# Causal masking of the row-maximum scores rebuilt from two half-width matmuls, with new constant tables, a longer TensorE warm-up and a Pool drain

A Trainium2 kernel in raw Bass, reviewed for correctness before it was run.

## The reference

~~~python
import numpy as np
import jax
import jax.numpy as jnp
def _softmax(x, axis=-1):
    return jax.nn.softmax(x, axis=axis)
def _gelu(x):
    return jax.nn.gelu(x, approximate=True)
def _silu(x):
    return jax.nn.silu(x)
def _sigmoid(x):
    return jax.nn.sigmoid(x)
def _layernorm(x, axis=-1, eps=1e-05):
    m = jnp.mean(x, axis=axis, keepdims=True)
    v = jnp.var(x, axis=axis, keepdims=True)
    return (x - m) / jnp.sqrt(v + eps)
def _scatter_add(tgt, idx, src, axis=0):
    return tgt.at[idx].add(src)
def _segment_sum(src, seg, n):
    return jax.ops.segment_sum(src, seg, n)
kernel_name = 'mk_decoder_postln_d1_seqx_r4_2d93b8'
def setup_inputs(seed: int=0):
    np.random.seed(seed)
    _w = jnp.asarray
    def _rec_inputs():
        import jax
        import jax.numpy as jnp
        _rk = jax.random.key(seed)
        x = -0.0002928 + 1 * jax.random.normal(jax.random.fold_in(_rk, 1), (4, 1024, 256), jnp.float32)
        _lenS = 1024 - jax.random.randint(jax.random.fold_in(_rk, 7), (4,), 0, max(1, 1024 // 4) + 1, jnp.int32)
        _lenS2 = 64 - jax.random.randint(jax.random.fold_in(_rk, 8), (4,), 0, max(1, 64 // 4) + 1, jnp.int32)
        _ctx_1024P = jax.random.normal(jax.random.fold_in(_rk, 11), (4, 16, 256), jnp.float32)
        _ctx_1024c = jax.random.dirichlet(jax.random.fold_in(_rk, 511), 0.3 * jnp.ones((16,), jnp.float32), (4, 64))
        _ctx_1024t = jnp.einsum('bsk,bkd->bsd', _ctx_1024c, _ctx_1024P)
        _ctx_1024t = _ctx_1024t * jax.lax.rsqrt(jnp.mean(jnp.square(_ctx_1024t)) + 1e-12) * 0.953939
        ctx_1024 = -1.39393e-06 + 0.999914 * (_ctx_1024t + 0.3 * jax.random.normal(jax.random.fold_in(_rk, 611), (4, 64, 256), jnp.float32))
        _validS = jnp.arange(1024)[None, :] < _lenS[:, None]
        _validS2 = jnp.arange(64)[None, :] < _lenS2[:, None]
        _causal = jnp.tril(jnp.ones((1024, 1024), dtype=bool))
        mask_1x1xSxS2_bk1 = jnp.broadcast_to(_validS2[0:1, None, None, :], (1, 1, 1024, 64))
        return (x, ctx_1024, mask_1x1xSxS2_bk1)
    x, ctx_1024, mask_1x1xSxS2_bk1 = _rec_inputs()
    def _L0_attn_setup():
        import jax, jax.numpy as jnp
        import numpy as np
        B, T, C, H = (4, 512, 256, 16)
        INIT_STD = 0.02
        key = jax.random.key(seed)
        ks = jax.random.split(key, 9)
        x = jax.random.normal(ks[0], (B, T, C), dtype=jnp.float32)
        def dense(kw):
            return jax.random.normal(kw, (C, C), dtype=jnp.float32) * INIT_STD
        return {'x': x, 'Wq': dense(ks[1]), 'bq': jnp.zeros((C,), jnp.float32), 'Wk': dense(ks[2]), 'bk': jnp.zeros((C,), jnp.float32), 'Wv': dense(ks[3]), 'bv': jnp.zeros((C,), jnp.float32), 'Wo': dense(ks[4]), 'bo': jnp.zeros((C,), jnp.float32)}
    _L0_attn_all = _L0_attn_setup()
    _L0_attn_in = {k: v for k, v in _L0_attn_all.items() if k in ('Wq', 'bq', 'Wk', 'bk', 'Wv', 'bv', 'Wo', 'bo')}
    del _L0_attn_all
    def _L0_xattn_setup():
        import jax, jax.numpy as jnp
        import numpy as np
        D_MODEL = 256
        N_HEADS = 16
        D_K = D_MODEL // N_HEADS
        B, S = (2, 512)
        key = jax.random.key(seed)
        ks = jax.random.split(key, 8)
        scale = 1.0 / np.sqrt(D_MODEL)
        inp = {'query': jax.random.normal(ks[0], (B, S, D_MODEL), dtype=jnp.float32), 'key': jax.random.normal(ks[1], (B, S, D_MODEL), dtype=jnp.float32), 'value': jax.random.normal(ks[2], (B, S, D_MODEL), dtype=jnp.float32), 'mask': jnp.triu(jnp.ones((1, 1, S, S), dtype=bool), k=1), 'w_q': jax.random.normal(ks[3], (D_MODEL, D_MODEL), dtype=jnp.float32) * scale, 'w_k': jax.random.normal(ks[4], (D_MODEL, D_MODEL), dtype=jnp.float32) * scale, 'w_v': jax.random.normal(ks[5], (D_MODEL, D_MODEL), dtype=jnp.float32) * scale, 'w_o': jax.random.normal(ks[6], (D_MODEL, D_MODEL), dtype=jnp.float32) * scale}
        return inp
    _L0_xattn_all = _L0_xattn_setup()
    _L0_xattn_in = {k: v for k, v in _L0_xattn_all.items() if k in ('w_q', 'w_k', 'w_v', 'w_o')}
    del _L0_xattn_all
    def _L0_ffn_setup():
        import jax, jax.numpy as jnp
        import numpy as np
        HIDDEN = 256
        INNER = 1024
        def _weight_quant(w):
            scale = 1.0 / jnp.clip(jnp.mean(jnp.abs(w)), 1e-05)
            wq = jnp.clip(jnp.round(w * scale), -1.0, 1.0) / scale
            return w + jax.lax.stop_gradient(wq - w)
        def _act_quant(x):
            scale = 127.0 / jnp.clip(jnp.max(jnp.abs(x), axis=-1, keepdims=True), 1e-05)
            xq = jnp.clip(jnp.round(x * scale), -128.0, 127.0) / scale
            return x + jax.lax.stop_gradient(xq - x)
        def _bitlinear(x, w):
            return jnp.einsum('bsi,oi->bso', _act_quant(x), _weight_quant(w))
        key = jax.random.key(seed)
        k0, k1, k2, k3 = jax.random.split(key, 4)
        x = jax.random.normal(k0, (4, 512, HIDDEN), dtype=jnp.float32)
        w_gate = jax.random.normal(k1, (INNER, HIDDEN), dtype=jnp.float32) / np.sqrt(HIDDEN)
        w_up = jax.random.normal(k2, (INNER, HIDDEN), dtype=jnp.float32) / np.sqrt(HIDDEN)
        w_down = jax.random.normal(k3, (HIDDEN, INNER), dtype=jnp.float32) / np.sqrt(INNER)
        return {'x': x, 'w_gate': w_gate, 'w_up': w_up, 'w_down': w_down}
    _L0_ffn_all = _L0_ffn_setup()
    _L0_ffn_in = {k: v for k, v in _L0_ffn_all.items() if k in ('w_gate', 'w_up', 'w_down')}
    del _L0_ffn_all
    return {'x': x, 'ctx_1024': ctx_1024, 'mask_1x1xSxS2_bk1': mask_1x1xSxS2_bk1, 'L0_attn_Wq': _L0_attn_in['Wq'], 'L0_attn_bq': _L0_attn_in['bq'], 'L0_attn_Wk': _L0_attn_in['Wk'], 'L0_attn_bk': _L0_attn_in['bk'], 'L0_attn_Wv': _L0_attn_in['Wv'], 'L0_attn_bv': _L0_attn_in['bv'], 'L0_attn_Wo': _L0_attn_in['Wo'], 'L0_attn_bo': _L0_attn_in['bo'], 'L0_xattn_w_q': _L0_xattn_in['w_q'], 'L0_xattn_w_k': _L0_xattn_in['w_k'], 'L0_xattn_w_v': _L0_xattn_in['w_v'], 'L0_xattn_w_o': _L0_xattn_in['w_o'], 'L0_ffn_w_gate': _L0_ffn_in['w_gate'], 'L0_ffn_w_up': _L0_ffn_in['w_up'], 'L0_ffn_w_down': _L0_ffn_in['w_down']}
def reference(x, ctx_1024, mask_1x1xSxS2_bk1, L0_attn_Wq, L0_attn_bq, L0_attn_Wk, L0_attn_bk, L0_attn_Wv, L0_attn_bv, L0_attn_Wo, L0_attn_bo, L0_xattn_w_q, L0_xattn_w_k, L0_xattn_w_v, L0_xattn_w_o, L0_ffn_w_gate, L0_ffn_w_up, L0_ffn_w_down):
    import jax
    import jax.numpy as jnp
    def _L0_attn_ref(x, Wq, bq, Wk, bk, Wv, bv, Wo, bo):
        import jax, jax.numpy as jnp
        import numpy as np
        B, T, C, H = (4, 512, 256, 16)
        INIT_STD = 0.02
        b, t, c = x.shape
        hd = c // H
        def split_heads(y):
            return jnp.transpose(y.reshape(b, t, H, hd), (0, 2, 1, 3))
        q = split_heads(x @ Wq + bq)
        k = split_heads(x @ Wk + bk)
        v = split_heads(x @ Wv + bv)
        scale = 1.0 / jnp.sqrt(jnp.float32(hd))
        att = jnp.einsum('bhqd,bhkd->bhqk', q, k) * scale
        mask = jnp.tril(jnp.ones((t, t), dtype=bool))[None, None]
        att = jnp.where(mask, att, jnp.float32(-jnp.inf))
        att = jax.nn.softmax(att, axis=-1)
        y = jnp.einsum('bhqk,bhkd->bhqd', att, v)
        y = jnp.transpose(y, (0, 2, 1, 3)).reshape(b, t, c)
        return y @ Wo + bo
    def _L0_xattn_ref(query, key, value, mask, w_q, w_k, w_v, w_o):
        import jax, jax.numpy as jnp
        import numpy as np
        D_MODEL = 256
        N_HEADS = 16
        D_K = D_MODEL // N_HEADS
        B, S = (2, 512)
        def split_heads(x, w):
            y = jnp.einsum('bsd,ed->bse', x, w)
            return y.reshape(x.shape[0], x.shape[1], N_HEADS, D_K).transpose(0, 2, 1, 3)
        Q = split_heads(query, w_q)
        K = split_heads(key, w_k)
        V = split_heads(value, w_v)
        scores = jnp.einsum('bhqd,bhkd->bhqk', Q, K) / jnp.sqrt(jnp.float32(D_K))
        scores = jnp.where(mask, jnp.float32(-1000000000.0), scores)
        attn = jax.nn.softmax(scores, axis=-1)
        out = jnp.einsum('bhqk,bhkd->bhqd', attn, V)
        out = out.transpose(0, 2, 1, 3).reshape(query.shape[0], query.shape[1], D_MODEL)
        return jnp.einsum('bsd,ed->bse', out, w_o)
    def _L0_ffn_ref(x, w_gate, w_up, w_down):
        import jax, jax.numpy as jnp
        import numpy as np
        HIDDEN = 256
        INNER = 1024
        def _weight_quant(w):
            scale = 1.0 / jnp.clip(jnp.mean(jnp.abs(w)), 1e-05)
            wq = jnp.clip(jnp.round(w * scale), -1.0, 1.0) / scale
            return w + jax.lax.stop_gradient(wq - w)
        def _act_quant(x):
            scale = 127.0 / jnp.clip(jnp.max(jnp.abs(x), axis=-1, keepdims=True), 1e-05)
            xq = jnp.clip(jnp.round(x * scale), -128.0, 127.0) / scale
            return x + jax.lax.stop_gradient(xq - x)
        def _bitlinear(x, w):
            return jnp.einsum('bsi,oi->bso', _act_quant(x), _weight_quant(w))
        gate = jax.nn.silu(_bitlinear(x, w_gate))
        up = _bitlinear(x, w_up)
        return _bitlinear(gate * up, w_down)
    x = _layernorm(x + _L0_attn_ref(x, L0_attn_Wq, L0_attn_bq, L0_attn_Wk, L0_attn_bk, L0_attn_Wv, L0_attn_bv, L0_attn_Wo, L0_attn_bo), axis=-1)
    x = _layernorm(x + _L0_xattn_ref(x, ctx_1024, ctx_1024, mask_1x1xSxS2_bk1, L0_xattn_w_q, L0_xattn_w_k, L0_xattn_w_v, L0_xattn_w_o), axis=-1)
    x = _layernorm(x + _L0_ffn_ref(x, L0_ffn_w_gate, L0_ffn_w_up, L0_ffn_w_down), axis=-1)
    return x
_drawn_inputs = setup_inputs
def setup_inputs(seed=0):
    import zlib
    import numpy as np
    out = dict(_drawn_inputs(seed))
    spreads = {'L0_attn_bq': (0.0, 0.8),
     'L0_attn_bk': (0.0, 0.8),
     'L0_attn_bv': (0.0, 0.28),
     'L0_attn_bo': (0.0, 0.1)}
    factors = {'L0_attn_Wq': 8.0, 'L0_attn_Wk': 8.0, 'L0_attn_Wv': 6.827}
    for name, (base, spread) in spreads.items():
        noise = np.random.default_rng([zlib.crc32(name.encode()), seed]).standard_normal(out[name].shape)
        drawn = base * np.exp(spread * noise) if base else spread * noise
        out[name] = jnp.asarray(drawn.astype(out[name].dtype))
    for name, factor in factors.items():
        out[name] = (out[name] * factor).astype(out[name].dtype)
    return out
~~~

## The kernel before

This version passed the check below.

Parts that the change does not touch are left out, as marked.

~~~python
from collections import Counter, namedtuple
from contextlib import ExitStack
import concourse.bass as bass
from concourse import mybir
F32 = mybir.dt.float32
BF16 = mybir.dt.bfloat16
U8 = mybir.dt.uint8
ALU = mybir.AluOpType
ACT = mybir.ActivationFunctionType
AX = mybir.AxisListType
P = 128
BANK = 512
NBANK = 8
EPS = 1e-5
QMIN = 1e-5
QMAX = 127.0
ROUND = 1.5 * 2.0 ** 23
NEG = -1e30
OFF = -2.0 ** 100
Q_PART = [0, 0, 1, 1, 0, 2]
K_PART = [0, 1, 0, 1, 2, 0]
MAIN = 4
SUM_BANK = 7
SCORE2_PAIR = 4
GROUP_ORDER = [(0, 0), (0, 1), (1, 0), (1, 1), (0, 2), (0, 3), (1, 2), (1, 3)]
LAST_ORDER = [(0, 0), (0, 1), (1, 0), (0, 2), (0, 3), (1, 1), (1, 2), (1, 3)]
PARTS, LAST_PARTS = [(0, 4), (4, 4)], [(0, 4), (4, 2), (6, 2)]
ORDER = (
# ... lines 29 to 67 left out
class Unit:
    def __init__(self, kind, b, idx, taker=None):
        self.kind, self.b, self.idx, self.taker = kind, b, idx, taker
        self.banks, self.before, self.ready, self.taken, self.nth = [], [], 0, 0, 0
    @property
    def bank(self):
        return self.banks[0]
def decoder_layer(nc, x, x_cols, ctx_cols, mask_cols, Wq, bq, Wk, bk, Wv, bv, Wo, bo, Xq, Xk, Xv, Xo, Wgate, Wup, Wdown, out):
    NB, T, C = x.shape
    TK = mask_cols.shape[0] // 2
    H = 16
    D = C // H
    F = Wgate.shape[1]
    TB, CC, FC = T // P, C // P, F // P
    HG = 4
    NG = H // HG
    GE = NG // 2
    HC = P // D
    QC = T // BANK
    TH = BANK // P
    FH = F // BANK
    HALF = P // 2
    SH = len(Q_PART) - MAIN
    DV = 32
    DA = D + 1
    SCALE = float(D) ** -0.5
    WCOUNT = 1.0 / (F * C)
    PROBS = 3 * HG * BANK
    SLOTS = 4
    MOVED_MAIN, MOVED_REST = 16 * MAIN, 16 * (len(Q_PART) - MAIN)
    QUARTERS = 4
    BY_POOL = 0
    def first_mover(g, n):
        return "pool" if n % 2 == BY_POOL else ("sp", "act")[g % 2]
    assert P % D == 0 and T == 2 * BANK and 2 * TK == P and MAIN * D == HALF and SH < MAIN and C == 2 * P and F == 2 * BANK
    pieces = [(t, e, h) for e in range(CC) for h in range(QC) for t in range(2)]
    NP = len(pieces)
    PE_ = NP // CC
    assert PE_ == SLOTS
    steps, begin, after, diag_count = [], [], [], []
    for b in range(NB):
# ... lines 109 to 114 left out
        NS = len(steps[b])
        begin.append({(s[1], s[0]): n for n, s in enumerate(steps[b]) if s[5]})
        after.append({(s[1], s[0]): n + 1 for n, s in enumerate(steps[b]) if s[6]})
        diag_count.append([sum(s[4] for s in steps[b][:n + 1]) for n in range(NS)])
    probs_at, probs_over, kept, at = {}, {}, [], 0
    for b in range(NB):
        for n, s in enumerate(steps[b]):
            size = HG * (BANK - s[3])
            at = at if at + size <= PROBS else 0
            probs_at[b, n] = at
            probs_over[b, n] = max((j for j, (p, q) in enumerate(kept) if p < at + size and at < q), default=None)
            kept.append((at, at + size))
            at += size
    max_units = {0: [], 1: []}
    for qb in range(TB):
# ... lines 130 to 132 left out
        if c > 0:
            max_units[c] += [(qb, 0, BANK, [p], False) for p in range(HG // 2)]
        max_units[c] += [(qb, k0, w - k0, list(range(p, p + n)), True) for p in range(0, HG // 2, n)]
    def maxima(b, c, g):
        return [Unit("max", b, (c, g, i), "dve") for i in range(len(max_units[c]))]
# ... lines 138 to 147 left out
    def part_of(b, t):
        return max(r for r, (first, n) in enumerate(parts(b)) if first <= t)
    def part_tiles(b, r):
        return range(parts(b)[r][0], sum(parts(b)[r]))
# ... lines 152 to 155 left out
    def banks_of(u):
        n = 2 if u.kind == "score2" else 1
        return [k + i for k in u.banks for i in range(n)]
    def post(b, r):
        ts, m = part_tiles(b, r), share(b, r)
# ... lines 161 to 196 left out
    for b in range(NB):
        for n, (g, c, kb, off, diag, begins, ends) in enumerate(steps[b]):
            chains["a"] += [Unit("scores", b, (n, 0)), Unit("scores", b, (n, 1))] + ([Unit("causal", b, n)] if diag else [])
            chains["o"] += [Unit("pv", b, n)] + ([Unit("o_copy", b, n), Unit("turn", b, (c, g), "dve")] if ends else [])
        for c, g in GROUP_ORDER if b < NB - 1 else LAST_ORDER:
# ... lines 202 to 215 left out
    for name in ORDER:
        if name.isdigit():
            order[-1].banks.append(int(name))
        else:
            order.append(next(turns[name]))
# ... lines 221 to 224 left out
    for u in order:
# ... lines 226 to 236 left out
        if u.kind == "scores" or u.taker:
            banks = banks_of(u)
            u.before = [owner[k] for k in banks if k in owner]
            owner.update((k, u) for k in banks)
        if u.taker:
            if u.kind == "max":
                count["max"] += 1
                u.ready = u.taken = count["max"]
                c, g, i = u.idx
                left[u.b, c, g] = left.get((u.b, c, g), len(max_units[c])) - 1
                if left[u.b, c, g] == 0:
                    shift_of[u.b, c, g] = count["shift"]
                    count["shift"] += 1
            else:
                count["unit"] += 1
                count[u.taker] += 1
                u.ready, u.taken = count["unit"], count[u.taker]
    def half(b, c):
        return b * QC + c
    def diagonals(b, n):
        return b * diag_count[b][-1] + diag_count[b][n]
    x_v = x.rearrange("b (t p) c -> b p t c", p=P)
    xT_v = x_cols.rearrange("b (d p) t -> b p d t", p=P)
    ctxT_v = ctx_cols.rearrange("b (d p) k -> b p d k", p=P)
    out_v = out.rearrange("b (t p) c -> b p t c", p=P)
    with ExitStack() as st:
        def sb(name, shape, dt=F32):
            return st.enter_context(nc.sbuf_tensor(name, shape, dt))
        wq, wk, wv, wo = (sb(f"w_{n}", [P, CC, C]) for n in "qkvo")
        xw = [sb(f"xw_{n}", [P, CC, C]) for n in "qkvo"]
        gateT, upT = sb("gateT", [P, CC, F], BF16), sb("upT", [P, CC, F], BF16)
        downT = sb("downT", [P, FC, C], BF16)
        bq_c, bk_c, bqs_c = sb("bq_c", [P, CC]), sb("bk_c", [P, CC]), sb("bqs_c", [P, CC])
        bv_b, bo_b = sb("bv_b", [P, C]), sb("bo_b", [P, C])
        ident, ident_h = sb("ident", [P, P]), sb("ident_h", [P, P], BF16)
        ones, ones_h = sb("ones", [P, P]), sb("ones_h", [P, P], BF16)
        pick_h, causal = sb("pick_h", [P, P + HALF], BF16), sb("causal", [P, P], BF16)
        maskT = sb("maskT", [TK + H, T], BF16)
        off_pick = sb("off_pick", [TK + H, H, TK], BF16)
        headmask, oddmask = sb("headmask", [P, HC]), sb("oddmask", [P, 2])
        half_c = sb("half_c", [P, TH])
        round_c, unround_c = sb("round_c", [P, 1]), sb("unround_c", [P, 1])
        wsum, wmean, wscale = sb("wsum", [P, 3]), sb("wmean", [P, 3]), sb("wscale", [P, 3])
        wdq = sb("wdq", [P, 3])
        xt = sb("xt", [P, TB, C])
        y = sb("y", [P, TB, C])
        xT = sb("xT", [P, QC, CC, BANK])
        ctxT = sb("ctxT", [P, CC, P])
        k2 = sb("k2", [P, CC, 2, TK])
        q_mask, k_mask = sb("q_mask", [P, 2, T], BF16), sb("k_mask", [P, CC, 2, HG, TK], BF16)
        four = [slice(0, TK), slice(TK, P)]
        v2 = sb("v2", [P, H // 2, DV])
        q_stack, k_stack = sb("q_stack", [P, 2, QC, H // 2, BANK], BF16), sb("k_stack", [P, 2, H // 2, T], BF16)
        v_aug = sb("v_aug", [P, TB, H * DA + DV - DA])
        probs = sb("probs", [P, PROBS])
        o_sb = sb("o_sb", [P, 2, BANK])
        shift = sb("shift", [P, QC, NG, 2, HG * TH])
        shift_h, shiftT = sb("shift_h", [P, 2, 32], BF16), sb("shiftT", [P, 2, 32], BF16)
        rden = sb("rden", [P, 2, HG * TH])
        shift2 = sb("shift2", [P, TB, H], BF16)
        stats, mv = sb("stats", [P, TB, 6]), sb("mv", [P, TB, 2])
        veps, rstd, mean_off = sb("veps", [P, TB]), sb("rstd", [P, TB]), sb("mean_off", [P, TB])
        amax, qs = sb("amax", [P, TB]), sb("qs", [P, TB])
        dq_g, dq_u = sb("dq_g", [P, TB]), sb("dq_u", [P, TB])
        amax2, qs2, dq_d = sb("amax2", [P, TB]), sb("qs2", [P, TB]), sb("dq_d", [P, TB])
        full = sb("full", [P, 2, BANK])
# ... lines 303 to 327 left out
        def room_of(u):
# ... lines 329 to 333 left out
            return late_room if is_late(u.b, r) else main_room
        def columns(b, r, base):
            first, n = parts(b)[r]
            return slice((first - base) * P, (first - base + n) * P)
        def parity(u):
            return u.idx[0] // share(u.b, u.idx[1]) % 2
# ... lines 340 to 344 left out
        ps = st.enter_context(nc.psum_tensor("ps", [P, NBANK, BANK], F32))
# ... lines 346 to 348 left out
        def pair(u):
            lower, upper = u.banks
            return ps[:, lower:upper + 1:upper - lower, :]
        def bank_h(k):
            return ps[:, k, :].bitcast(BF16)
        def sem(name):
            return st.enter_context(nc.semaphore(name))
# ... lines 356 to 416 left out
        def move_piece(engine, g, n, main, rest):
            t, _, h = pieces[n]
            rows, heads = slice(g % GE * P // GE, (g % GE + 1) * P // GE), slice(g * HG // 2, (g + 1) * HG // 2)
            for j, i in enumerate((K_PART, Q_PART)[t]):
                at, part = slice(j % MAIN, P, MAIN), j // MAIN
                dst = (k_stack[at, part, heads, h * BANK:(h + 1) * BANK], q_stack[at, part, h, heads, :])[t]
                engine.dma_start(dst, pieces_sb[n % SLOTS][rows, i, :]).then_inc((main, rest)[part][g][n % SLOTS], 16)
        @block.sync
        def _(sp):
# ... lines 426 to 431 left out
            def load_shift(b, c, g):
                m = shift_of[b, c, g]
                sp.wait_ge(shift_turned, m + 1)
                row = q_stack[SH:P:HALF, 1, c, g * HG // 2:(g + 1) * HG // 2, :].rearrange("j h (t i q) -> j i (h t) q", i=HG, q=P // HG)
                for i in range(HG):
                    sp.dma_start(row[:, i], shiftT[i * 32:i * 32 + HG * TH, m % 2, :]).then_inc(shift_loaded[m % 2], 16)
# ... lines 438 to 449 left out
            sp.wait_ge(keys_zeroed, 1)
            sp.dma_start(k_stack[SH:P:HALF, 1, :, :].rearrange("j h t -> j (h t)"), ones_h[:]).then_inc(ones_moved, 16)
            for u in order:
                if u.kind == "move":
# ... lines 454 to 475 left out
                    if u.b > 0:
                        sp.wait_ge(stored, 16 * (half(u.b - 1, u.idx) + 1))
                    elif u.idx == 0:
                        sp.wait_ge(tern_cast, 3)
                    sp.dma_start(xt[:, u.idx * TH:(u.idx + 1) * TH, :],
                                 x_v[u.b, :, u.idx * TH:(u.idx + 1) * TH, :]).then_inc(res_loaded[u.idx], 16)
                if u.kind == "store":
                    wait_normed(sp, u.b, u.idx, 2)
                    ts = slice(parts(u.b)[u.idx][0], sum(parts(u.b)[u.idx]))
                    sp.dma_start(out_v[u.b, :, ts, :], xt[:, ts, :]).then_inc(stored, 16)
            sp.wait_ge(stored, 16 * sum(len(parts(b)) for b in range(NB)))
        @block.gpsimd
        def _(pool):
            n_const, n_means = [0], [0]
            def made(ins):
                n_const[0] += 1
                ins.then_inc(pool_ready, 1)
                pool.wait_ge(pool_ready, n_const[0])
            for t in (ident, ident_h):
                made(pool.memset(t[:], 0.0))
                made(pool.affine_select(out=t[:], in_=t[:], compare_op=ALU.not_equal, fill=1.0, base=0,
                                        pattern=[[-1, P]], channel_multiplier=1))
            made(pool.memset(round_c[:], ROUND))
            made(pool.memset(unround_c[:], -ROUND))
            made(pool.memset(ones[:], 1.0))
            made(pool.memset(ones_h[:], 1.0))
            made(pool.memset(pick_h[:], 0.0))
            made(pool.memset(causal[:], 0.0))
            for rows in four:
                made(pool.affine_select(out=pick_h[rows], in_=pick_h[rows], compare_op=ALU.not_equal, fill=1.0, base=HALF,
                                        pattern=[[-1, P + HALF]], channel_multiplier=1))
                made(pool.affine_select(out=causal[rows], in_=causal[rows], compare_op=ALU.is_ge, fill=NEG, base=0,
                                        pattern=[[-1, P]], channel_multiplier=1))
            made(pool.memset(shift_h[:], 0.0))
            made(pool.memset(q_stack[:, 1, :, :, :].rearrange("p c h q -> p (c h q)").bitcast(F32), 0.0))
            pool.memset(v2[:], 1.0).then_inc(consts_ready, 1)
            pool.wait_ge(keys_zeroed, 1)
            def make_masks():
                made(pool.memset(off_pick[:], 0.0))
                made(pool.affine_select(out=off_pick[0:TK], in_=off_pick[0:TK], compare_op=ALU.not_equal, fill=OFF, base=0,
                                        pattern=[[0, H], [-1, TK]], channel_multiplier=1))
                made(pool.affine_select(out=off_pick[TK:TK + H], in_=off_pick[TK:TK + H], compare_op=ALU.not_equal, fill=1.0,
                                        base=0, pattern=[[-1, H], [0, TK]], channel_multiplier=1))
                made(pool.memset(headmask[:], 1.0))
                made(pool.affine_select(out=headmask[:], in_=headmask[:], compare_op=ALU.is_ge, fill=0.0, base=0,
                                        pattern=[[-D, HC]], channel_multiplier=1))
                made(pool.affine_select(out=headmask[:], in_=headmask[:], compare_op=ALU.is_ge, fill=0.0, base=D - 1,
                                        pattern=[[D, HC]], channel_multiplier=-1))
                for j in range(2):
                    rows = k_mask[four[1 - j], :, j, :, :].rearrange("p e h k -> p e (h k)")
                    made(pool.memset(rows, 0.0))
                    for e in range(CC):
                        rows = k_mask[four[1 - j], e, j, :, :]
                        made(pool.affine_select(out=rows, in_=rows, compare_op=ALU.not_equal, fill=OFF, base=0,
                                                pattern=[[0, HG], [-1, TK]], channel_multiplier=1))
                pool.memset(half_c[:], -0.5).then_inc(masks_ready, 1)
                pool.wait_ge(masks_ready, 1)
            def split(b, n):
                m, src, dst = b * NP + n, full[:, n % 2, :], pieces_sb[n % SLOTS]
                if n >= SLOTS:
                    slot_left(pool, b, 0, n % SLOTS)
                else:
                    slot_left(pool, b - 1, CC - 1, n % SLOTS)
                if (b, n) == (1, 0):
                    pool.wait_ge(low_ready, NP)
                pool.wait_ge(act_taken, find["kq", b, n].taken)
                pool.tensor_copy(dst[:, 0, :], src).then_inc(high_ready, 1)
                pool.wait_ge(high_ready, m + 1)
                pool.tensor_tensor(src, src, dst[:, 0, :], ALU.subtract).then_inc(rest_ready, 1)
                pool.wait_ge(rest_ready, m + 1)
                pool.tensor_copy(dst[:, 1, :], src).then_inc(mid_ready, 1)
                pool.wait_ge(mid_ready, m + 1)
                pool.tensor_tensor(dst[:, 2, :], src, dst[:, 1, :], ALU.subtract).then_inc(low_ready, 1)
            for u in order:
                if u.kind == "move" and u.b == 0:
                    g, h = u.idx
                    for n in [n for n in pieces_of(g, h) if first_mover(g, n) == "pool"]:
                        pool.wait_ge(low_ready, n + 1)
                        move_piece(pool, g, n, first_main, first_rest)
                    if (g, h) == (1, 1):
                        make_masks()
                if u.kind == "tern":
                    n = u.idx
                    pool.wait_ge(tern_ready, n + 1)
                    pool.tensor_scalar((gateT, upT, downT)[n][:].rearrange("p c n -> p (c n)"), raw[n], -ROUND, 1.0, ALU.add, ALU.mult
                                       ).then_inc(tern_cast, 1)
                if u.kind == "causal":
                    pool.wait_ge(probs_ready, 2 * pv_order(u.b, u.idx))
                    blk = probs_of(u.b, u.idx)[:, :, 0:P]
                    pool.affine_select(out=blk, in_=blk, compare_op=ALU.is_ge, fill=0.0, base=0,
                                       pattern=[[0, HG], [1, P]], channel_multiplier=-1).then_inc(probs_masked, 1)
                if u.kind == "bias":
                    pool.wait_ge(wo_loaded, 32)
                    pool.wait_ge(res_loaded[u.idx], 16 * (u.b + 1))
                    for t in tiles(u.idx):
                        pool.tensor_tensor(xt[:, t, :], xt[:, t, :], bo_b[:], ALU.add).then_inc(biased, 1)
                if u.kind == "split" and u.b > 0:
                    split(u.b, u.idx)
                if u.kind == "qcast":
                    e, r = u.idx
                    R, at = late_room if is_late(u.b, r) else main_room, columns(u.b, r, 0)
                    last = sum(parts(u.b)[r]) - 1
                    pool.wait_ge(act_taken, find["q2", u.b, (e // share(u.b, r) * share(u.b, r), r)].taken)
                    if e > 0:
                        pool.wait_ge(unit_ready, find["max2", u.b, (last, e - 1)].ready)
                    elif u.b > 0:
                        pool.wait_ge(unit_ready, find["max2", u.b - 1, (last, CC - 1)].ready)
                    pool.drain()
                    for j, rows in enumerate(four):
                        ins = pool.tensor_copy(q_mask[rows, j, at], R.q2T[rows, e, here(u)])
                    ins.then_inc(q_cast, 1)
# ... lines 587 to 593 left out
                if u.kind == "scales":
                    ts = slice(parts(u.b)[u.idx][0], sum(parts(u.b)[u.idx]))
                    pool.wait_ge(x_scaled, find["quantum", u.b, u.idx].nth + 1)
                    pool.wait_ge(wscale_ready, 1)
# ... lines 598 to 609 left out
                if u.kind == "apply":
# ... lines 611 to 613 left out
                    else:
                        pool.wait_ge(stats_ready, find["stats", u.b, u.idx].nth + 1)
                        of, n_means[0] = slice(ts[0], ts[-1] + 1), n_means[0] + 1
                        pool.tensor_scalar(mean_off[:, of], mv[:, of, 0], -1.0, 1.0, ALU.mult, ALU.mult)
                        pool.tensor_scalar(veps[:, of], mv[:, of, 1], EPS, 1.0, ALU.add, ALU.mult).then_inc(means_ready, 1)
# ... lines 619 to 627 left out
        def _(pe):
            def free(u):
                for o in u.before:
# ... lines 631 to 636 left out
                    else:
                        pe.wait_ge(dve_taken, o.taken)
            def stir(u, n):
                for i in range(n):
                    pe.transpose(ps[:, u.bank, 0:P], ident[:], ident[:])
            def turn(u, src):
                for i, tile in enumerate(src):
                    for s, rows in enumerate(four):
                        mm = pe.transpose(ps[:, u.banks[s], i * HALF:(i + 1) * HALF], tile[rows], ident[rows, rows])
                return mm
            def turn_h(u, src):
                for i, tile in enumerate(src):
                    for s, rows in enumerate(four):
                        mm = pe.transpose(bank_h(u.banks[s])[:, i * HALF:(i + 1) * HALF], tile[rows], ident_h[rows, rows])
                return mm
            def turn_sums(u, src):
                for i, tile in enumerate(src):
                    for s, rows in enumerate((four[0], slice(HALF, P - DV + DA))):
                        n = rows.stop - rows.start
                        mm = pe.transpose(ps[:, u.banks[s], i * HALF:i * HALF + n], tile[rows], ident[rows, rows])
                return mm
            def turn_part(u, src):
                return turn(u, [src(t)[:, d * P:(d + 1) * P] for d in range(CC) for t in part_tiles(u.b, u.idx[1])])
            def tokens(u, w, src):
                for i in range(2):
                    for d in range(CC):
                        mm = pe.matmul(ps[:, u.bank, i * C:(i + 1) * C], src[:, d, i * P:(i + 1) * P], w[:, d, :],
                                       start=(d == 0), stop=(d == CC - 1))
                return mm
            def make(u):
                kind, k, b, R = u.kind, u.bank, u.b, room_of(u)
                free(u)
                if kind == "kq":
                    t, e, h = pieces[u.idx]
                    if b == 0 and u.idx == 0:
                        stir(u, 15)
                    if b == 0 and u.idx < 2:
                        pe.wait_ge(kq_loaded[1 - t], 16)
                    pe.wait_ge(x_loaded[h], 16 * (b + 1))
                    for d in range(CC):
                        mm = pe.matmul(ps[:, k, :], (wk, wq)[t][:, d, e * P:(e + 1) * P],
                                       xT[:, h, d, :], start=(d == 0), stop=(d == CC - 1))
                elif kind == "v":
                    if b == 0 and u.idx == 0:
                        pe.wait_ge(v_loaded, 32)
                    mm = tokens(u, wv, xT[:, u.idx // TH, :, u.idx % TH * P:(u.idx % TH + 2) * P])
                elif kind == "wsum":
                    pe.wait_ge(wsum_ready, 3)
                    mm = pe.matmul(ps[:, k, 0:3], ones[:], wsum[:], start=True, stop=True)
                elif kind == "k2":
                    pe.wait_ge(ctx_loaded, 16 * (b + 1))
                    if b == 0:
                        pe.wait_ge(xw_loaded[1], 16)
                    for d in range(CC):
                        mm = pe.matmul(ps[:, k, 0:TK], xw[1][:, d, u.idx * P:(u.idx + 1) * P], ctxT[:, d, 0:TK],
                                       start=(d == 0), stop=(d == CC - 1))
                elif kind == "v2":
                    if b == 0:
                        pe.wait_ge(xw_loaded[2], 16)
                    for d in range(CC):
                        mm = pe.matmul(ps[:, k, 0:C], ctxT[:, d, :], xw[2][:, d, :], start=(d == 0), stop=(d == CC - 1))
                elif kind == "turn":
                    c, g = u.idx
                    m = o_order(b, c, g)
                    pe.wait_ge(o_copied, m)
# ... lines 702 to 724 left out
                elif kind == "max2":
# ... lines 726 to 732 left out
                    for j in range(2):
                        mm = pe.matmul(ps[:, k, j * HG * TK:(j + 1) * HG * TK], q_mask[:, j, t * P:(t + 1) * P],
                                       k_mask[:, e, j, :, :].rearrange("p h k -> p (h k)"), start=True, stop=True)
                elif kind == "max2T":
                    ts = part_tiles(b, u.idx)
                    pe.wait_ge(dve_taken, find["max2", b, (ts[-1], CC - 1)].taken)
                    for i, t in enumerate(ts):
                        mm = pe.transpose(bank_h(k)[TK:TK + H, i * P:(i + 1) * P], shift2[:, t, :], ident_h[:])
                elif kind == "score2":
# ... lines 742 to 745 left out
                    for j in range(SCORE2_PAIR):
                        p = p0 + j
                        pe.matmul(at[j], off_pick[:, 2 * p:2 * p + 2, :].rearrange("p h k -> p (h k)"), maskT[:, columns(b, r, 0)],
                                  start=True, stop=False)
                    for j in range(SCORE2_PAIR):
                        e, i = 2 * (p0 + j) // HC, 2 * (p0 + j) % HC
                        rows = slice(i * D, (i + 2) * D)
                        mm = pe.matmul(at[j], k2[rows, e, :, :].rearrange("p j k -> p (j k)"), R.q2T[rows, e, here(u)],
                                       start=False, stop=True)
                elif kind == "pv2":
                    g0, r = u.idx
# ... lines 757 to 760 left out
                    for s in range(m):
                        for i in range(HG):
                            for j in range(2):
                                p, rows = 2 * g0 + s * HG + i, slice(j * TK, (j + 1) * TK)
                                mm = pe.matmul(ps[DV * i:DV * (i + 1), u.banks[j], s * w:(s + 1) * w], v2[rows, p, :],
                                               R.p2[rows, p % R.p2.shape[1], here(u)], start=True, stop=True)
                elif kind == "turn2":
                    n, r = u.idx
# ... lines 769 to 796 left out
                                       start=(d == 0), stop=(d == CC - 1))
                elif kind == "hT":
                    t = u.idx[0]
                    pe.wait_ge(hid_cast, find["hcast", b, t].nth + 1)
                    src = whole(R, t)
                    mm = turn_h(u, [src[:, f * P:(f + 1) * P] for f in range(FC)])
                elif kind == "down":
                    pe.wait_ge(act_taken, find["hT", b, (u.idx, 0)].taken)
                    if b == 0:
                        pe.wait_ge(tern_cast, 3)
                    for f in range(FC):
                        mm = pe.matmul(ps[:, k, 0:C], R.hT[:, u.idx % R.hT.shape[1], f, :], downT[:, f, :],
                                       start=(f == 0), stop=(f == FC - 1))
                mm.then_inc(unit_ready, 1)
            def max_unit(u):
                c, g, i = u.idx
                qb, k0, w, pairs, diag = max_units[c][i]
                free(u)
                if (u.b, i) == (0, 0):
                    pe.wait_ge(consts_ready, 1)
                if i == 0:
                    for n in (2 * c, 2 * c + 1):
                        wait_main(pe, u.b, g, n)
                for j, p in enumerate(pairs):
                    h, end = g * HG // 2 + p, (j + 1) * w
                    for s, rows in enumerate(four):
                        mm = pe.matmul(ps[:, u.banks[s], end - w:end], q_stack[rows, 0, c, h, qb % TH * P:(qb % TH + 1) * P],
                                       k_stack[rows, 0, h, k0:k0 + w], start=True, stop=not diag)
                    if diag:
                        for s, rows in enumerate(four):
                            pe.matmul(ps[:, u.banks[s], end - P:end], pick_h[rows, HALF:P + HALF], causal[rows, :],
                                      start=False, stop=False)
                        for s, rows in enumerate(four):
                            mm = pe.matmul(ps[:, u.banks[s], end - HALF:end], pick_h[rows, 0:P], causal[rows, 0:HALF],
                                           start=False, stop=True)
                mm.then_inc(max_scores, 1)
            def scores(u):
                b, (n, pair) = u.b, u.idx
                g, c, kb, off, diag, first, last = steps[b][n]
                free(u)
                if first and pair == 0:
                    s = shift_of[b, c, g]
                    pe.wait_ge(shift_loaded[s % 2], 16 * HG * (s // 2 + 1))
                if (b, n, pair) == (0, 0, 0):
                    pe.wait_ge(ones_moved, 16)
                if first and pair == 0:
                    for j in (2 * c, 2 * c + 1):
                        wait_rest(pe, b, g, j)
                h = g * HG // 2 + pair
                for part in range(2):
                    for i, rows in enumerate(four):
                        mm = pe.matmul(ps[:, u.banks[i], 0:BANK - off], k_stack[rows, part, h, kb * P:(kb + 1) * P],
                                       q_stack[rows, part, c, h, off:BANK], start=(part == 0), stop=(part == 1))
                mm.then_inc(scores_ready, 1)
            def outputs(b, n):
                g, c, kb, off, diag, first, last = steps[b][n]
                pe.wait_ge(probs_ready, 2 * pv_order(b, n))
                pe.wait_ge(dve_taken, find["v", b, kb // 2 * 2].taken)
                if diag:
                    pe.wait_ge(probs_masked, diagonals(b, n))
                m = o_order(b, c, g)
                if first and m > 1:
                    pe.wait_ge(o_copied, m - 1)
                for i in range(HG):
# ... lines 861 to 877 left out
        def _(act):
            def take_turned(dst, src):
                if dst.shape[2] == BANK:
                    rows = dst.rearrange("p d q -> p (d q)").rearrange("p (n s q) -> p s n q", s=2, q=HALF)
                    return act.activation(rows, src.rearrange("p s (n q) -> p s n q", q=HALF), ACT.Copy)
                for s in range(2):
                    ins = act.activation(dst.rearrange("p d (i s q) -> p s d i q", s=2, q=HALF)[:, s],
                                         src[:, s].rearrange("p (d i q) -> p d i q", d=CC, q=HALF), ACT.Copy)
                return ins
            def several(u, buffer):
# ... lines 888 to 890 left out
            def take(u):
# ... lines 892 to 911 left out
                elif kind == "score2":
# ... lines 913 to 916 left out
                    w = BANK // share(b, r)
                    for k in u.banks:
                        ins = act.activation(R.p2[:, at:at + 2, here(u)], ps[:, k:k + 2, 0:w], ACT.Exp)
                        at += 2
# ... lines 921 to 1010 left out
        def _(dve):
# ... lines 1012 to 1020 left out
            def normalise(u, dst, m):
                n = divided[0]
                divided[0] += 1
                o = pair(u)[:, :, 0:TH * HALF].rearrange("p s (n h d) -> p s n h d", h=2, d=DV)
                r = rden[:, n % 2, :].rearrange("p (s n h) -> p s n h", s=2, h=2)
                dve.reciprocal(r, o[:, :, :, :, D]).then_inc(rden_ready, 1)
# ... lines 1027 to 1035 left out
            def take(u):
# ... lines 1037 to 1045 left out
                elif kind == "k2":
                    if (b, u.idx) == (0, 0):
                        dve.wait_ge(masks_ready, 1)
                        link(dve.tensor_reduce(oddmask[:], headmask[:].rearrange("p (n j) -> p j n", j=2), AX.X, ALU.max))
                    for j, rows in enumerate(four):
                        dve.tensor_tensor(k_mask[rows, u.idx, j, :, :], ps[rows, k, 0:TK].unsqueeze(1).broadcast_to([TK, HG, TK]),
                                          headmask[rows, j * HG:(j + 1) * HG].unsqueeze(2).broadcast_to([TK, HG, TK]), ALU.mult)
# ... lines 1053 to 1065 left out
                elif kind == "max2":
                    t, e = u.idx
                    ins = dve.tensor_reduce(shift2[:, t, e * HC:(e + 1) * HC],
                                            ps[:, k, :].rearrange("p (h k) -> p h k", k=TK), AX.X, ALU.max, negate=True)
                elif kind == "max2T":
                    at = columns(b, u.idx, 0)
                    ins = dve.tensor_copy(maskT[TK:TK + H, at], bank_h(k)[TK:TK + H, 0:at.stop - at.start])
                elif kind == "turn":
                    c, g = u.idx
                    if b > 0:
                        dve.wait_ge(unit_ready, find["yT", b - 1, (0, c)].ready)
                    heads = slice(g * HG * D, (g + 1) * HG * D)
                    ins = normalise(u, y[:, c * TH:(c + 1) * TH, heads].rearrange("p i (h d) -> p i h d", d=D), 1)
                elif kind == "turn2":
# ... lines 1080 to 1124 left out
            def quantise(b, r):
                ts = slice(parts(b)[r][0], sum(parts(b)[r]))
                wait_normed(dve, b, r, 1)
                link(dve.tensor_reduce(amax[:, ts], xt[:, ts, :], AX.X, ALU.max, apply_absolute_value=True))
                link(dve.reciprocal(qs[:, ts], amax[:, ts]))
                dve.tensor_scalar(qs[:, ts], qs[:, ts], 1.0 / QMIN, QMAX, ALU.min, ALU.mult).then_inc(x_scaled, 1)
            def hidden_quantum(u):
                b, t = u.b, u.idx
                dve.wait_ge(dve_taken, find["up", b, (t, FH - 1)].taken)
                link(dve.tensor_reduce(amax2[:, t:t + 1], room_of(u).hid[:, t % TH, :], AX.X, ALU.max, apply_absolute_value=True))
                link(dve.reciprocal(qs2[:, t:t + 1], amax2[:, t:t + 1]))
                dve.tensor_scalar(qs2[:, t:t + 1], qs2[:, t:t + 1], 1.0 / QMIN, QMAX, ALU.min, ALU.mult
                                  ).then_inc(hid_scaled, 1)
            def take_max(u):
# ... lines 1139 to 1144 left out
                dve.tensor_reduce(to[:, :, pairs[0]:pairs[-1] + 1, qb % TH],
                                  pair(u)[:, :, 0:len(pairs) * w].rearrange("p j (h w) -> p j h w", w=w),
                                  AX.X, ALU.max, negate=True).then_inc(max_taken, 1)
                if i == len(max_units[c]) - 1:
                    dve.wait_ge(max_taken, u.taken)
# ... lines 1150 to 1161 left out
            for u in order:
                if u.kind == "v" and (u.b, u.idx) == (0, 0):
                    dve.wait_ge(v_loaded, 32)
                if u.kind == "maskin":
                    dve.wait_ge(mask_loaded, 16)
                    for dst, rows in ((maskT[four[0], :], four[0]), (q_mask[four[0], 1, :], four[0]), (q_mask[four[1], 0, :], four[1])):
                        ins = dve.tensor_copy(dst, mask_raw[rows, :])
                    ins.then_inc(mask_ready, 1)
# ... lines 1170 to 1192 left out
def kernel(**inputs):
# ... lines 1194 to 1213 left out
    for name in ("w_gate", "w_up", "w_down"):
        data[name] = np.asarray(inputs[f"L0_ffn_{name}"]).T
    nc = bacc.Bacc("TRN2", target_bir_lowering=False, num_devices=1, dynamic_dma_scratch_size=4096)
    arrays, args = {}, []
    for name, a in data.items():
        a = np.ascontiguousarray(a)
        arrays[f"in_{name}"] = a
        args.append(nc.dram_tensor(f"in_{name}", a.shape, mybir.dt.from_np(a.dtype), kind="ExternalInput").ap())
    args.append(nc.dram_tensor("out_x", x.shape, F32, kind="ExternalOutput").ap())
# ... lines 1223 to 1226 left out
~~~

## The change

The row-maximum pass adds the causal mask to the diagonal 128 by 128 block through small matmuls against constant tables. The new tables let each 64-key half of the block be masked by one 64-column matmul per row half, where the first of the two previous matmuls streamed 128 columns. Row 63 of the triangle is all zeros, so it is reused to carry a full row of NEG that blocks keys 64 to 127 for queries 0 to 63. TensorE also gets 25 warm-up transposes where it had 15, and Pool drains after building the later masks.

~~~diff
--- before.py
+++ after.py
@@ -269,9 +269,9 @@
         bq_c, bk_c, bqs_c = sb("bq_c", [P, CC]), sb("bk_c", [P, CC]), sb("bqs_c", [P, CC])
         bv_b, bo_b = sb("bv_b", [P, C]), sb("bo_b", [P, C])
         ident, ident_h = sb("ident", [P, P]), sb("ident_h", [P, P], BF16)
         ones, ones_h = sb("ones", [P, P]), sb("ones_h", [P, P], BF16)
-        pick_h, causal = sb("pick_h", [P, P + HALF], BF16), sb("causal", [P, P], BF16)
+        pick_h, causal = sb("pick_h", [P, 2 * P], BF16), sb("causal", [P, P], BF16)
         maskT = sb("maskT", [TK + H, T], BF16)
         off_pick = sb("off_pick", [TK + H, H, TK], BF16)
         headmask, oddmask = sb("headmask", [P, HC]), sb("oddmask", [P, 2])
         half_c = sb("half_c", [P, TH])
@@ -501,12 +501,20 @@
             made(pool.memset(ones_h[:], 1.0))
             made(pool.memset(pick_h[:], 0.0))
             made(pool.memset(causal[:], 0.0))
             for rows in four:
-                made(pool.affine_select(out=pick_h[rows], in_=pick_h[rows], compare_op=ALU.not_equal, fill=1.0, base=HALF,
-                                        pattern=[[-1, P + HALF]], channel_multiplier=1))
+                made(pool.affine_select(out=pick_h[rows], in_=pick_h[rows], compare_op=ALU.not_equal, fill=1.0, base=0,
+                                        pattern=[[-1, 2 * P]], channel_multiplier=1))
+                made(pool.affine_select(out=pick_h[rows], in_=pick_h[rows], compare_op=ALU.not_equal, fill=1.0, base=P + HALF,
+                                        pattern=[[-1, 2 * P]], channel_multiplier=1))
+                made(pool.affine_select(out=pick_h[rows, P + HALF:2 * P], in_=pick_h[rows, P + HALF:2 * P], compare_op=ALU.not_equal,
+                                        fill=0.0, base=1 - HALF, pattern=[[0, HALF]], channel_multiplier=1))
+                made(pool.affine_select(out=pick_h[rows, P:P + HALF], in_=pick_h[rows, P:P + HALF], compare_op=ALU.not_equal,
+                                        fill=1.0, base=1 - HALF, pattern=[[0, HALF]], channel_multiplier=1))
                 made(pool.affine_select(out=causal[rows], in_=causal[rows], compare_op=ALU.is_ge, fill=NEG, base=0,
-                                        pattern=[[-1, P]], channel_multiplier=1))
+                                        pattern=[[0, 2], [-1, HALF]], channel_multiplier=1))
+                made(pool.affine_select(out=causal[rows, HALF:P], in_=causal[rows, HALF:P], compare_op=ALU.not_equal, fill=NEG,
+                                        base=1 - HALF, pattern=[[0, HALF]], channel_multiplier=1))
             made(pool.memset(shift_h[:], 0.0))
             made(pool.memset(q_stack[:, 1, :, :, :].rearrange("p c h q -> p (c h q)").bitcast(F32), 0.0))
             pool.memset(v2[:], 1.0).then_inc(consts_ready, 1)
             pool.wait_ge(keys_zeroed, 1)
@@ -553,8 +561,9 @@
                         pool.wait_ge(low_ready, n + 1)
                         move_piece(pool, g, n, first_main, first_rest)
                     if (g, h) == (1, 1):
                         make_masks()
+                        pool.drain()
                 if u.kind == "tern":
                     n = u.idx
                     pool.wait_ge(tern_ready, n + 1)
                     pool.tensor_scalar((gateT, upT, downT)[n][:].rearrange("p c n -> p (c n)"), raw[n], -ROUND, 1.0, ALU.add, ALU.mult
@@ -668,9 +677,9 @@
                 free(u)
                 if kind == "kq":
                     t, e, h = pieces[u.idx]
                     if b == 0 and u.idx == 0:
-                        stir(u, 15)
+                        stir(u, 25)
                     if b == 0 and u.idx < 2:
                         pe.wait_ge(kq_loaded[1 - t], 16)
                     pe.wait_ge(x_loaded[h], 16 * (b + 1))
                     for d in range(CC):
@@ -822,14 +831,13 @@
                     for s, rows in enumerate(four):
                         mm = pe.matmul(ps[:, u.banks[s], end - w:end], q_stack[rows, 0, c, h, qb % TH * P:(qb % TH + 1) * P],
                                        k_stack[rows, 0, h, k0:k0 + w], start=True, stop=not diag)
                     if diag:
-                        for s, rows in enumerate(four):
-                            pe.matmul(ps[:, u.banks[s], end - P:end], pick_h[rows, HALF:P + HALF], causal[rows, :],
-                                      start=False, stop=False)
-                        for s, rows in enumerate(four):
-                            mm = pe.matmul(ps[:, u.banks[s], end - HALF:end], pick_h[rows, 0:P], causal[rows, 0:HALF],
-                                           start=False, stop=True)
+                        for part in range(2):
+                            at, keys = slice(part * P, (part + 1) * P), slice(part * HALF, (part + 1) * HALF)
+                            for s, rows in enumerate(four):
+                                mm = pe.matmul(ps[:, u.banks[s], end - P + part * HALF:end - HALF + part * HALF], pick_h[rows, at],
+                                               causal[rows, keys], start=False, stop=part == 1)
                 mm.then_inc(max_scores, 1)
             def scores(u):
                 b, (n, pair) = u.b, u.idx
                 g, c, kb, off, diag, first, last = steps[b][n]
~~~

## The check

The check is the build for the chip, then a run in the instruction-level simulator with its race detector on. The run must end, and the outputs must be finite and agree with the reference within bounds. The ways it can end:

A. it passes
B. a data race: two accesses to the same memory (SBUF, PSUM or DRAM) that nothing orders, a PSUM bank conflict among them
C. a semaphore race: a wait that different increments can meet, or an increment or clear that is not ordered with a wait and can change what the wait sees
D. deadlock or hang: instructions wait on each other for ever, whether the build finds the cycle, the simulator stops, or the run times out
E. NaN or inf turns up in an output or on the way
F. wrong values: finite, but they differ from the reference by more than the check allows
G. a read of memory that was never written or still holds another tile's data, or an access out of bounds
H. the build refuses the kernel: no space, an operand or instruction that the hardware rules do not allow, or a check of the builder such as low-precision accumulation
I. the chip stops the program with an error

## The review, before the run

**Mask values, the riskiest arithmetic.** Let p be the row within a 64-partition half. The earlier tables already relied on this counting, because both halves used the same `base=HALF`.

- The first two selects set `pick_h[p, p]` and `pick_h[p, 192+p]` to 1.
- The third has `base=1 - HALF`, so its value is p-63 and it fires only at p=63. It clears columns 192:256 of that row.
- The fourth sets columns 128:192 of row 63 to 1.
- `causal` with `pattern=[[0, 2], [-1, HALF]]` becomes two copies of the same triangle, NEG where key index jj > p. Row 63 is all zeros in both copies, and the last select then makes `causal[63, 64:128]` all NEG.

Part 0 uses `pick_h[rows, 0:128]` and `causal[rows, 0:64]`. Query m<64 receives triangle row m over keys 0..63, and queries 64..127 receive zero.

Part 1 uses columns 128:256 and `causal[rows, 64:128]`. Queries 0..63 select only row 63, so all 64 keys get NEG. Query 64+p with p<63 receives triangle row p. Query 127 selects nothing and sees every key. This is the exact causal mask, with one NEG per masked score, so there is no overflow. The products 0 × -1e30 are zeros.

**Output columns.** `end - P + part * HALF:end - HALF + part * HALF` gives [end-128, end-64) and then [end-64, end). Both lie inside the `end - w:end` written by the `start=True` matmul, so the written-bits are set and both parts add. Operand shapes are [64,128] and [64,64] into [128,64], all bf16 inputs. Each `s` keeps its own bank, as before.

**Stop flags.** The final stop still covers only [end-64, end), the same columns as in the version that passed. A later pair's `start=True` clears bits only after the earlier pair in that bank has finished, which is also unchanged.

**Ordering of the tables.** Every select goes through `made`, which increments `pool_ready` and waits for that exact count, so the in-place rewrites are serial. `consts_ready` is raised by the `v2` memset after all of them. TensorE waits `consts_ready` before the first maximum unit.

**Counts.** Per half, the selects go from 2 to 6, so `pool_ready` reaches 24 before the `v2` memset where it reached 16. A fixed `pool_ready` wait above 10 in another engine would now be met too early. The constants up to `ones_h` take counts 1 to 8 and precede the change. The later constants have their own signals, `consts_ready` and `masks_ready`, in the visible code. No visible wait outside `made` uses `pool_ready`.

**Warm-up.** `stir(u, 25)` comes after `free(u)` in the same unit and bank. The following kq matmul uses `start=(d == 0)` and overwrites. No semaphore is involved.

**Drain.** `pool.drain()` follows a wait on `masks_ready`. Pool DMAs already issued do not depend on later Pool instructions, so no cycle appears. The same call already stands in `qcast`.

**Space.** `pick_h` grows from 384 to 512 bytes per partition. `dynamic_dma_scratch_size=4096` suggests a tight budget. The visible buffers, with the piece slots estimated, come to about 190 KiB of the 224 KiB that the Trainium skill's SBUF page gives, less scratch. The buffers left out could fill most of the rest, but a shortfall of under 128 bytes is unlikely.

**Least trusted place.** The `causal[rows]` select has a one-dimensional 128-column free shape but a two-dimensional pattern of 2 × 64. Every other visible select matches its operand's dimensions. The element counts agree, and a row-major walk gives the intended values. A builder that insists on equal rank would refuse it.

A 0.88, B 0.02, C 0.01, D 0.01, E 0.01, F 0.02, G 0.01, H 0.04, I 0.00

Forecast: A.

## The result

The version passed the check. It also gave the right result on a Trainium2 chip.

## Which parts matter

Each of these was run through the same check:

- the change without its part at lines 273 to 273 (from `pick_h, causal = sb("pick_h", [P, P + HALF], BF16), sb("causal", [P, P`) of the kernel before: was refused by the build ("IndexError: slice (Some(192), Some(256), None) for dimension 1 is out of range [0, 192] for [128, 192] /   line 1231, in kernel: decoder_layer(nc, *args) /   line 487, in decoder_layer: @block.gpsimd")
- the change without its part at lines 557 to 557 (from `if u.kind == "tern":`) of the kernel before: passed the check
- the change without its part at lines 826 to 831 (from `for s, rows in enumerate(four):`) of the kernel before: passed the check

## Why

**Table width and bounds.** `pick_h` has to be `[P, 2 * P]`, because the new selects address columns up to 256. With the declaration left at 192 columns, the build refused the slice 192 to 256 in the Pool block. That is the only one of the three parts left out whose absence broke the check.

**Order of the table writes.** Each select rewrites its table in place, and later ones overwrite what earlier ones put in row 63. `made` raises `pool_ready` and then waits for that exact count, so each is complete before the next starts. The count is 8 after `ones_h`, 10 after the two clears, 22 after twelve selects and 24 before the `v2` memset. That memset raises `consts_ready`, and the first maximum unit waits `pe.wait_ge(consts_ready, 1)`. Without the waits in `made`, a Pool core could start the next select before the other cores have finished. Not run.

**The mask, by hand.** With part 0, query m below 64 takes triangle row m over keys 0 to 63. With part 1, queries 0 to 63 take row 63, which is NEG in `causal[63, 64:128]`, and query 64+p takes triangle row p for p below 63. Query 127 takes nothing. Both outputs lie inside the columns that the `start=True` matmul has just written, so they add to the scores. This is the causal mask.

**What the check says about that mask.** Very little. In the run with the old matmuls kept over the new tables, the mask is wrong.
- Columns 64 to 127 of `pick_h` are now zero, and columns 128 to 191 hold only row 63.
- The first old matmul therefore gives queries 64 to 127 NEG on all of keys 64 to 127.
- The second gives queries 0 to 63 a triangle on keys 64 to 127.
- Keys 0 to 63 get no mask at all.

That run passed.

The visible code gives the likely reason. The maxima are reduced with `negate=True`, turned, and loaded by `load_shift` into one row per half of `q_stack` that meets a ones row of `k_stack`. They act as a per-query shift, which cancels when the output is divided by its own sum (`dve.reciprocal(r, ...)`). The true causal cut is made on the probabilities by Pool's `affine_select` with `fill=0.0` in the `causal` unit. A maximum over somewhat wrong keys stays harmless while the exponentials neither overflow nor vanish.

**A slip that could matter.** If every key of one query were masked, its shift would be near 1e30. If both parts used `slice(HALF, P)` for `keys`, query 63 of the first block would get NEG on all 128 keys, and the exponential would probably overflow. Not run.

**Drain, warm-up, space.** The run without `pool.drain()` passed, so this check does not need it; `make_masks` already ends on `pool.wait_ge(masks_ready, 1)`. The 25 transposes write a bank after `free(u)`, and the next matmul there starts with `start=(d == 0)`. Leaving out the warm-up change was not run. The passing build settles the space for the wider table.

**Not settled.** No run left out the `pick_h` selects or the `causal` selects. No run measured time, so whether the halves, the drain or the longer warm-up help is open. The step from maximum to shift is partly in lines left out.

## On a chip

This version was also right on a Trainium2 chip, so for these inputs the pass carried over. The PSUM page of the Trainium skill says that a first matmul clears the written-bits of the whole bank on its quadrants, silently; here each pair finishes its mask before the next pair starts, by the loop in `max_unit`. Since the output tolerates a wrong maximum mask in the simulator run above, the chip result does not show the mask table exact either, and nothing shown compares timing.

## The review in hindsight

The forecast was right. Its sound steps were the row-by-row trace of the tables (which the check, as the run above shows, hardly tests), the containment of both outputs in the `start=True` columns, and the ordering through `made` and `consts_ready`.

There is one real flaw. The section "Mask values, the riskiest arithmetic" stops at "This is the exact causal mask" and never follows the maximum to its use. It does not say whether the outputs need that mask to be exact. The run with the old matmuls over the new tables gives a wrong mask and still passes. `load_shift`, the `ones_moved` row, the `reciprocal` and the `affine_select` on the probabilities were all visible. They indicate that the maximum is a shift that cancels, so the place is less sensitive than "riskiest arithmetic" suggests. The danger there is overflow or underflow in the exponentials, rather than an inexact maximum as such.

The place named as least trusted, a two-dimensional pattern on a one-dimensional operand, was accepted by the build. The guess about space also held. The review found the drain harmless but did not say whether it was needed; the run without it passed.

## What to carry to other kernels

When a table or mask feeds a row maximum used only as a softmax shift, follow the value to its use before ranking its risk: in the run above a wrong mask still passed. For the same reason, a passing check does not prove such a mask right, so work it out row by row. When new code indexes a constant table further, compare its largest column with the declared width; of the three parts left out in turn, that was the one whose absence the build refused.
